# Moving the value planes of the early item list from the vector engine to GpSimd

A Trainium2 kernel in raw Bass, reviewed for correctness before it was run.

## The reference

~~~python
import numpy as np
import jax
import jax.numpy as jnp
def _softmax(x, axis=-1):
    return jax.nn.softmax(x, axis=axis)
def _gelu(x):
    return jax.nn.gelu(x, approximate=True)
def _silu(x):
    return jax.nn.silu(x)
def _sigmoid(x):
    return jax.nn.sigmoid(x)
def _layernorm(x, axis=-1, eps=1e-05):
    m = jnp.mean(x, axis=axis, keepdims=True)
    v = jnp.var(x, axis=axis, keepdims=True)
    return (x - m) / jnp.sqrt(v + eps)
def _scatter_add(tgt, idx, src, axis=0):
    return tgt.at[idx].add(src)
def _segment_sum(src, seg, n):
    return jax.ops.segment_sum(src, seg, n)
kernel_name = 'mk_prb_d1_jaxref_r8_58298f'
def setup_inputs(seed: int=0):
    np.random.seed(seed)
    _w = jnp.asarray
    def _L0_attn_setup():
        import jax, jax.numpy as jnp
        import numpy as np
        N_HEAD = 16
        key = jax.random.key(seed)
        k1, k2, k3, k4, k5 = jax.random.split(key, 5)
        B, T, C = (8, 256, 128)
        hs = C // N_HEAD
        return {'ids': jax.random.normal(k1, (B, T, C), dtype=jnp.float32), 'qkv_w': jax.random.normal(k2, (3 * hs, C), dtype=jnp.float32) * C ** (-0.5), 'qkv_b': jax.random.normal(k3, (3 * hs,), dtype=jnp.float32) * 0.02, 'proj_w': jax.random.normal(k4, (C, C), dtype=jnp.float32) * C ** (-0.5), 'proj_b': jax.random.normal(k5, (C,), dtype=jnp.float32) * 0.02}
    _L0_attn_in = _L0_attn_setup()
    def _L0_ffn_setup():
        import jax, jax.numpy as jnp
        import numpy as np
        B, T, D, FF, E, TOP_K = (4, 256, 128, 512, 8, 2)
        key = jax.random.key(seed)
        k0, k1, k2, k3 = jax.random.split(key, 4)
        x = jax.random.normal(k0, (B, T, D), dtype=jnp.float32)
        router_w = jax.random.normal(k1, (E, D), dtype=jnp.float32) * D ** (-0.5)
        w1 = jax.random.normal(k2, (E, D, FF), dtype=jnp.float32) * D ** (-0.5)
        w2 = jax.random.normal(k3, (E, FF, D), dtype=jnp.float32) * FF ** (-0.5)
        return {'x': x, 'router_w': router_w, 'w1': w1, 'w2': w2}
    _L0_ffn_in = _L0_ffn_setup()
    _d = {'L0_attn_ids': _L0_attn_in['ids'], 'L0_attn_qkv_w': _L0_attn_in['qkv_w'], 'L0_attn_qkv_b': _L0_attn_in['qkv_b'], 'L0_attn_proj_w': _L0_attn_in['proj_w'], 'L0_attn_proj_b': _L0_attn_in['proj_b'], 'L0_ffn_router_w': _L0_ffn_in['router_w'], 'L0_ffn_w1': _L0_ffn_in['w1'], 'L0_ffn_w2': _L0_ffn_in['w2']}
    _x0 = _d['L0_attn_ids']
    _d['L0_attn_ids'] = jax.random.normal(jax.random.fold_in(jax.random.key(seed), 1), (16, 256, 128), dtype=_x0.dtype)
    del _x0
    return _d
def reference(L0_attn_ids, L0_attn_qkv_w, L0_attn_qkv_b, L0_attn_proj_w, L0_attn_proj_b, L0_ffn_router_w, L0_ffn_w1, L0_ffn_w2):
    def _L0_attn_ref(ids, qkv_w, qkv_b, proj_w, proj_b):
        import jax, jax.numpy as jnp
        import numpy as np
        N_HEAD = 16
        B, T, C = ids.shape
        hs = qkv_w.shape[0] // 3
        qkv = ids @ qkv_w.T + qkv_b
        q, k, v = jnp.split(qkv, 3, axis=-1)
        wei = jnp.einsum('btd,bsd->bts', q, k)
        tril = jnp.tril(jnp.ones((T, T), dtype=bool))
        wei = jnp.where(tril, wei, jnp.float32(0.0))
        out_h = jnp.einsum('bts,bsd->btd', wei, v)
        out = jnp.tile(out_h, (1, 1, N_HEAD))
        return out @ proj_w.T + proj_b
    def _L0_ffn_ref(x, router_w, w1, w2):
        import jax, jax.numpy as jnp
        import numpy as np
        B, T, D, FF, E, TOP_K = (4, 256, 128, 512, 8, 2)
        b, t, d = x.shape
        e, k = (router_w.shape[0], TOP_K)
        xf = x.reshape(-1, d)
        n = xf.shape[0]
        logits = xf @ router_w.T
        topv, topi = jax.lax.top_k(logits, k)
        topw = jax.nn.softmax(topv.astype(jnp.float32), axis=-1).astype(x.dtype)
        idx_flat = topi.reshape(-1)
        w_flat = topw.reshape(-1)
        sort_idx = jnp.argsort(idx_flat)
        src = jnp.repeat(jnp.arange(n), k)
        rev = src[sort_idx]
        sw = w_flat[sort_idx]
        perm = xf[rev]
        chunks = perm.reshape(e, n * k // e, d)
        h = jax.nn.gelu(jnp.einsum('ecd,edf->ecf', chunks, w1), approximate=False)
        y = jnp.einsum('ecf,efd->ecd', h, w2).reshape(n * k, d)
        y = y * sw[:, None]
        out = jnp.zeros((n, d), dtype=x.dtype).at[rev].add(y)
        return out.reshape(b, t, d)
    x = L0_attn_ids
    xn = _layernorm(x, axis=-1)
    x = x + _L0_attn_ref(xn, L0_attn_qkv_w, L0_attn_qkv_b, L0_attn_proj_w, L0_attn_proj_b) + _L0_ffn_ref(xn, L0_ffn_router_w, L0_ffn_w1, L0_ffn_w2)
    return x
_drawn_inputs = setup_inputs
def setup_inputs(seed=0):
    import zlib
    import numpy as np
    out = dict(_drawn_inputs(seed))
    spreads = {}
    factors = {'L0_attn_proj_b': 198.065,
     'L0_ffn_router_w': 8.0,
     'L0_ffn_w1': 7.826,
     'L0_ffn_w2': 7.146,
     'L0_attn_qkv_b': 2.726}
    for name, (base, spread) in spreads.items():
        noise = np.random.default_rng([zlib.crc32(name.encode()), seed]).standard_normal(out[name].shape)
        drawn = base * np.exp(spread * noise) if base else spread * noise
        out[name] = jnp.asarray(drawn.astype(out[name].dtype))
    for name, factor in factors.items():
        out[name] = (out[name] * factor).astype(out[name].dtype)
    return out
~~~

## The kernel before

This version passed the check below.

~~~python
from contextlib import ExitStack
import concourse.bass as bass
from concourse import mybir
ALU = mybir.AluOpType
ACT = mybir.ActivationFunctionType
AX = mybir.AxisListType
F32 = mybir.dt.float32
BF16 = mybir.dt.bfloat16
I32 = mybir.dt.int32
U32 = mybir.dt.uint32
P = 128
EPS = 1e-5
FILL = -3.0e38
class Steps:
    def __init__(self, engine, semaphore):
        self.engine, self.semaphore, self.count, self.base = engine, semaphore, 0, 0
    def end(self, instruction):
        instruction.then_inc(self.semaphore, 1)
        self.count += 1
    def settle(self):
        self.engine.wait_ge(self.semaphore, self.base + self.count)
def layer_program(nc, ids, qkv_w, qkv_b, proj_w, proj_b, router_w, w1, w2, out):
    B, T, D = ids.shape
    HS = qkv_w.shape[0] // 3
    NH = D // HS
    KROW, VROW, RROW = 32, 64, 72
    ROWS = RROW + router_w.shape[0]
    E, _, FF = w1.shape
    N = B * T
    NT = N // P
    TG = 4
    NG = NT // TG
    ITEMS = 2 * NT
    CT = ITEMS // E
    HALF = 512
    HT = HALF // P
    PLACES = 2 * N // P
    EARLY = 2 * CT
    RAMP = 16
    BANKS = 4
    HOTS = ITEMS // 4
    FC = FF // P
    BT = T // P
    PAIRS = B // 2
    assert D == P and T == 2 * P and NG == E and PAIRS == NG and B == 2 * E
    assert CT * P == 2 * HALF and HS == 8 and E == 8
    x_rows = ids.rearrange("b t d -> (b t) d").rearrange("(i p) d -> p i d", p=P)
    out_rows = out.rearrange("b t d -> (b t) d").rearrange("(i p) d -> p i d", p=P)
    xn_dram = nc.dram_tensor("xn_scratch", [N, D], F32).ap()
    xn_rows = xn_dram.rearrange("(i p) d -> p i d", p=P)
    y_dram = nc.dram_tensor("y_scratch", [2 * N, D], F32).ap()
    y_rows = y_dram.rearrange("(k i p) d -> p k i d", k=2, p=P)
    w1_rows = w1.rearrange("e d f -> d e f")
    w2_rows = w2.rearrange("e (c p) d -> p e c d", p=P)
    with ExitStack() as ctx:
        def sb(name, shape, dt=F32):
            return ctx.enter_context(nc.sbuf_tensor(name, shape, dt))
        def sem(name):
            return ctx.enter_context(nc.semaphore(name))
        bank = [ctx.enter_context(nc.psum_tensor(f"bank{n}", [P, 512], F32)) for n in range(8)]
        turn_ps, mid_ps, y_ps, back_ps = bank[0:2], bank[2:4], bank[4:6], bank[6:8]
        x_all = sb("x_all", [P, NT, D])
        base = sb("base", [P, NT, D])
        qkv_t = sb("qkv_t", [P, N])
        logits = sb("logits", [P, NT, E])
        stats = sb("stats", [P, 2, TG, 6])
        mv = sb("mv", [P, 2, TG, 2])
        eps = sb("eps", [P, TG])
        var_eps = sb("var_eps", [P, 2, TG])
        power = sb("power", [P, TG])
        rstd = sb("rstd", [P, 2, TG])
        xn = sb("xn", [P, 2, TG, D])
        xn_t = sb("xn_t", [P, 2, TG * P])
        w_in = sb("w_in", [P, D])
        w_in_t = sb("w_in_t", [P, P])
        in_bias = sb("in_bias", [P, 1])
        proj_in = sb("proj_in", [P, D])
        proj_sum = sb("proj_sum", [P, HS])
        proj_t = sb("proj_t", [P, D])
        out_bias = sb("out_bias", [P, D])
        ident = sb("ident", [P, P])
        not_before = sb("not_before", [P, P], BF16)
        ones = sb("ones", [P, P], BF16)
        lane = sb("lane", [P, 1])
        item_tile = sb("item_tile", [P, ITEMS], BF16)
        prefer = sb("prefer", [P, E])
        best = sb("best", [P, 2, NT])
        hit = sb("hit", [P, 2, NT, E])
        hit_rank = sb("hit_rank", [P, NT])
        choice = sb("choice", [P, 2, NT, E])
        rest = sb("rest", [P, NT, E])
        chosen = sb("chosen", [P, E * NT], BF16)
        through = sb("through", [P, E * NT])
        place = sb("place", [P, E * NT])
        zeros = sb("zeros", [P, E * NT])
        pos = sb("pos", [P, ITEMS])
        pos_i = sb("pos_i", [P, ITEMS], I32)
        lo_i = sb("lo_i", [P, ITEMS], I32)
        hi_i = sb("hi_i", [P, ITEMS], I32)
        lo = sb("lo", [P, ITEMS], BF16)
        hi = sb("hi", [P, ITEMS], BF16)
        late = sb("late", [P, 2 * NT * D])
        y_in = late[:].rearrange("p (k i d) -> p k i d", k=2, i=NT)
        ramp = late[:, 0:P * ITEMS // 2].bitcast(BF16).rearrange("p (h j) -> p h j", j=ITEMS)
        lo_hot = late[:, P * ITEMS // 2:P * ITEMS].bitcast(BF16).rearrange("p (h j) -> p h j", j=ITEMS)
        hi_hot = sb("hi_hot", [P, PLACES, ITEMS], BF16)
        hi_val = sb("hi_val", [P, 2, PLACES, ITEMS], BF16)
        part = sb("part", [P, 2, PLACES])
        item = sb("item", [P, PLACES])
        second = sb("second", [P, PLACES])
        item_u = sb("item_u", [P, PLACES], U32)
        token_u = sb("token_u", [P, PLACES], U32)
        gap = sb("gap", [P, NT])
        weight = sb("weight", [P, 2, NT])
        wsum = sb("wsum", [P, NT])
        w1_s = [sb(f"w1_s{s}", [P, FF]) for s in range(2)]
        w2_s = [sb(f"w2_s{s}", [P, FC, D]) for s in range(2)]
        token_s = [sb(f"token_s{s}", [P, CT], U32) for s in range(2)]
        item_s = [sb(f"item_s{s}", [P, CT], U32) for s in range(2)]
        rows_s = [sb(f"rows_s{s}", [P, CT, D]) for s in range(2)]
        rows_t = sb("rows_t", [P, 2, HALF])
        mid = sb("mid", [P, 2, FC, HALF])
        y_s = [sb(f"y_s{s}", [P, CT, D]) for s in range(2)]
        k_s = [sb(f"k_s{s}", [P, 2 * T]) for s in range(2)]
        v_s = [sb(f"v_s{s}", [P, 2 * T]) for s in range(2)]
        vp_s = [sb(f"vp_s{s}", [P, 2 * BT, D]) for s in range(2)]
        wei_s = [[sb(f"wei_s{s}{a}", [P, 3 * P]) for a in range(2)] for s in range(2)]
        x_in = [sem(f"x_in{g}") for g in range(NG)]
        x_ready = sem("x_ready")
        w_in_zero = sem("w_in_zero")
        bias_zero = sem("bias_zero")
        w_in_in = sem("w_in_in")
        small_in = sem("small_in")
        proj_loaded = sem("proj_loaded")
        consts = sem("consts")
        pool_step = sem("pool_step")
        dve_step = sem("dve_step")
        held = sem("held")
        mv_ready = sem("mv_ready")
        var_ready = sem("var_ready")
        rstd_ready = sem("rstd_ready")
        xn_ready = sem("xn_ready")
        xn_stored = [sem(f"xn_stored{s}") for s in range(2)]
        w_in_turned = sem("w_in_turned")
        w_in_ready = sem("w_in_ready")
        proj_summed = sem("proj_summed")
        proj_turned = sem("proj_turned")
        proj_ready = sem("proj_ready")
        xn_turned = sem("xn_turned")
        xn_t_ready = sem("xn_t_ready")
        logits_done = sem("logits_done")
        logits_ready = sem("logits_ready")
        qkv_done = sem("qkv_done")
        qkv_ready = sem("qkv_ready")
        kv_in = [sem(f"kv_in{s}") for s in range(2)]
        chosen_ready = sem("chosen_ready")
        counted = sem("counted")
        gap_ready = sem("gap_ready")
        gap_exp = sem("gap_exp")
        hot_ready = sem("hot_ready")
        listed = sem("listed")
        list_ready = sem("list_ready")
        w_loaded = [sem(f"w_loaded{s}") for s in range(2)]
        gathered = [[sem(f"gathered{s}{c}") for c in range(2)] for s in range(2)]
        tokens_ready = sem("tokens_ready")
        items_ready = sem("items_ready")
        scattered = [sem(f"scattered{s}") for s in range(2)]
        rows_turned = sem("rows_turned")
        rows_t_ready = sem("rows_t_ready")
        mid_done = sem("mid_done")
        mid_ready = sem("mid_ready")
        y_done = sem("y_done")
        y_ready = sem("y_ready")
        y_free = sem("y_free")
        ramp_start = sem("ramp_start")
        kv_zero = sem("kv_zero")
        proj_zero = sem("proj_zero")
        wei_done = sem("wei_done")
        wei_out = sem("wei_out")
        wei_ready = sem("wei_ready")
        vp_done = sem("vp_done")
        vp_ready = sem("vp_ready")
        att_done = sem("att_done")
        att_out = sem("att_out")
        x_added = sem("x_added")
        scaled = sem("scaled")
        weights_ready = sem("weights_ready")
        out_bias_in = sem("out_bias_in")
        second_added = sem("second_added")
        combined = sem("combined")
        last_combined = sem("last_combined")
        out_stored = sem("out_stored")
        block = ctx.enter_context(nc.Block())
        @block.sync
        def _(sp):
            for g in range(NG // 2):
                sp.dma_start(x_all[:, g * TG:(g + 1) * TG, :], x_rows[:, g * TG:(g + 1) * TG, :]).then_inc(x_in[g], 16)
            def keys_values(i, p):
                at = i * (2 * T)
                sp.dma_start(k_s[p][0:HS, :], qkv_t[KROW:KROW + HS, bass.ds(at, 2 * T)]).then_inc(kv_in[p], 16)
                sp.dma_start(v_s[p][0:HS, :], qkv_t[VROW:VROW + HS, bass.ds(at, 2 * T)]).then_inc(kv_in[p], 16)
            for s in range(2):
                sp.sem_inc(xn_stored[s], 16)
            AHEAD = 5
            for g in range(-AHEAD, NG):
                if g + AHEAD < NG:
                    sp.wait_ge(x_in[g + AHEAD], 16)
                    sp.sem_inc(x_ready, 1)
                if g >= 0:
                    sp.wait_ge(xn_ready, g + 1)
                    sp.dma_start(xn_rows[:, g * TG:(g + 1) * TG, :], xn[:, g % 2, :, :]).then_inc(xn_stored[g % 2], 16)
                if g == 3:
                    sp.wait_ge(kv_zero, 4)
                if g in (3, 4):
                    sp.wait_ge(qkv_ready, g - 2)
                    keys_values(g - 3, g - 3)
            for s in range(2):
                sp.dma_start(w1_s[s][:], w1_rows[:, s, :]).then_inc(w_loaded[s], 16)
                sp.dma_start(w2_s[s][:], w2_rows[:, s, :, :]).then_inc(w_loaded[s], 16)
            sp.wait_ge(qkv_ready, NG)
            with sp.Fori(1, PAIRS // 2) as j:
                for p in range(2):
                    sp.wait_ge(vp_done, j * 2 + (p - 1))
                    keys_values(j * 2 + p, p)
            with sp.Fori(0, E // 2 - 1) as it:
                for s in range(2):
                    e = it * 2 + (2 + s)
                    sp.wait_ge(y_done, it * (2 * CT) + (s + 1) * CT)
                    sp.dma_start(w1_s[s][:], w1_rows[:, bass.ds(e, 1), :]).then_inc(w_loaded[s], 16)
                    sp.dma_start(w2_s[s][:], w2_rows[:, bass.ds(e, 1), :, :]).then_inc(w_loaded[s], 16)
            for s in range(2):
                sp.wait_ge(scattered[s], 16 * CT * E // 2)
            for g in range(NG):
                for k in range(2):
                    sp.dma_start(y_in[:, k, g * TG:(g + 1) * TG, :],
                                 y_rows[:, k, g * TG:(g + 1) * TG, :]).then_inc(x_in[g], 16)
            for g in range(NG):
                if g < NG - 1:
                    sp.wait_ge(combined, g + 1)
                else:
                    sp.wait_ge(last_combined, 1)
                sp.dma_start(out_rows[:, g * TG:(g + 1) * TG, :], base[:, g * TG:(g + 1) * TG, :]).then_inc(out_stored, 16)
            sp.wait_ge(out_stored, 16 * NG)
        @block.gpsimd
        def _(pool):
            step = Steps(pool, pool_step)
            nc.gpsimd.memset(w_in[:], 0.0).then_inc(w_in_zero, 1)
            nc.gpsimd.memset(in_bias[:], 0.0).then_inc(bias_zero, 1)
            nc.gpsimd.memset(power[:], -0.5)
            nc.gpsimd.memset(eps[:], EPS)
            step.end(nc.gpsimd.memset(ident[:], 0.0))
            step.settle()
            nc.gpsimd.affine_select(out=ident[:], in_=ident[:], compare_op=ALU.not_equal, fill=1.0, base=0,
                                    pattern=[[-1, P]], channel_multiplier=1).then_inc(consts, 1)
            nc.gpsimd.iota(ramp[:, 0:RAMP, :], [[1, RAMP], [0, ITEMS]], base=0, channel_multiplier=0,
                           allow_small_or_imprecise_dtypes=True).then_inc(ramp_start, 1)
            for s in range(2):
                nc.gpsimd.memset(k_s[s][:], 0.0).then_inc(kv_zero, 1)
                nc.gpsimd.memset(v_s[s][:], 0.0).then_inc(kv_zero, 1)
            nc.gpsimd.memset(proj_t[:], 0.0).then_inc(proj_zero, 1)
            with pool.Fori(0, NG // 2) as it:
                for s in range(2):
                    g = it * 2 + s
                    pool.wait_ge(mv_ready, g + 1)
                    nc.gpsimd.tensor_tensor(var_eps[:, s, :], mv[:, s, :, 1], eps[:], ALU.add).then_inc(var_ready, 1)
                    pool.wait_ge(var_ready, g + 1)
                    nc.gpsimd.tensor_tensor(rstd[:, s, :], var_eps[:, s, :], power[:], ALU.pow).then_inc(rstd_ready, 1)
            nc.gpsimd.memset(not_before[:], -1.0)
            nc.gpsimd.memset(ones[:], 1.0)
            nc.gpsimd.memset(zeros[:], 0.0)
            nc.gpsimd.iota(item_tile[:], [[1, ITEMS]], base=0, channel_multiplier=0, allow_small_or_imprecise_dtypes=True)
            nc.gpsimd.iota(lane[:], [[0, 1]], base=0, channel_multiplier=1, allow_small_or_imprecise_dtypes=True)
            step.end(nc.gpsimd.iota(prefer[:], [[-1, E]], base=E, channel_multiplier=0,
                                    allow_small_or_imprecise_dtypes=True))
            step.settle()
            nc.gpsimd.affine_select(out=not_before[:], in_=not_before[:], compare_op=ALU.is_ge, fill=0.0,
                                    base=0, pattern=[[-1, P]], channel_multiplier=1).then_inc(consts, 1)
            def mask(i, p):
                for a in range(2):
                    pool.wait_ge(wei_out, i * 2 + (a + 1))
                    pool.sem_inc(held, 1)
                    diagonal = wei_s[p][a][:].rearrange("p (b t) -> p b t", t=P)[:, 0:3:2, :]
                    nc.gpsimd.affine_select(out=diagonal, in_=diagonal, compare_op=ALU.is_ge, fill=0.0, base=0,
                                            pattern=[[0, 2], [1, P]], channel_multiplier=-1).then_inc(wei_ready, 1)
            with pool.Fori(0, 2) as j:
                for p in range(2):
                    mask(j * 2 + p, p)
            mask(PAIRS - 4, 0)
            pool.sem_inc(y_free, 2)
            def take_tokens(e):
                pool.wait_ge(tokens_ready, e + 1)
                pool.sem_inc(held, 1)
            def gather(s, first=0, end=CT):
                for t in range(first, end):
                    nc.gpsimd.indirect_dma_start(
                        out=rows_s[s][:, t, :], out_offset=None, in_=xn_dram,
                        in_offset=bass.IndirectOffsetOnAxis(ap=token_s[s][:, t:t + 1], axis=0),
                    ).then_inc(gathered[s][t // HT], 16)
            def scatter(e, s, wait_tiles=(HT, HT)):
                pool.wait_ge(items_ready, e + 1)
                t = 0
                for count in wait_tiles:
                    pool.wait_ge(y_ready, e * CT + (t + count + BANKS))
                    pool.sem_inc(held, 1)
                    for t in range(t, t + count):
                        nc.gpsimd.indirect_dma_start(
                            out=y_dram, out_offset=bass.IndirectOffsetOnAxis(ap=item_s[s][:, t:t + 1], axis=0),
                            in_=y_s[s][:, t, :], in_offset=None,
                        ).then_inc(scattered[s], 16)
                    t += 1
            for s in range(2):
                pool.wait_ge(xn_stored[s], 16 * (NG // 2 + 1))
            take_tokens(0)
            gather(0, 0, 2)
            mask(PAIRS - 3, 1)
            gather(0, 2)
            take_tokens(1)
            mask(PAIRS - 2, 0)
            gather(1, 0, 3)
            mask(PAIRS - 1, 1)
            gather(1, 3)
            def exchange(e, s):
                take_tokens(e + 2)
                gather(s)
            def confirm(s, count):
                pool.wait_ge(scattered[s], count * (16 * CT))
                pool.sem_inc(y_free, 1)
            exchange(0, 0)
            scatter(0, 0)
            with pool.Fori(0, (E - 4) // 2) as it:
                for s in (1, 0):
                    e = it * 2 + (2 - s)
                    exchange(e, s)
                    confirm(1 - s, it + 1)
                    scatter(e, s)
            exchange(E - 3, 1)
            confirm(0, E // 2 - 1)
            scatter(E - 3, 1)
            confirm(1, E // 2 - 1)
            scatter(E - 2, 0)
            scatter(E - 1, 1, (1,) * CT)
            for g in range(NG - 1):
                part_of_base = base[:, g * TG:(g + 1) * TG, :]
                pool.wait_ge(second_added, g + 1)
                pool.wait_ge(scaled, g + 1)
                nc.gpsimd.tensor_tensor(part_of_base, part_of_base, y_in[:, 0, g * TG:(g + 1) * TG, :],
                                        ALU.add).then_inc(combined, 1)
        @block.scalar
        def _(act):
            act.wait_ge(w_in_zero, 1)
            act.dma_start(w_in[0:HS, :], qkv_w[0:HS, :]).then_inc(w_in_in, 16)
            act.dma_start(w_in[KROW:KROW + HS, :], qkv_w[HS:2 * HS, :]).then_inc(w_in_in, 16)
            act.dma_start(w_in[VROW:VROW + HS, :], qkv_w[2 * HS:3 * HS, :]).then_inc(w_in_in, 16)
            act.dma_start(w_in[RROW:ROWS, :], router_w).then_inc(w_in_in, 16)
            for g in range(NG // 2, NG):
                act.dma_start(x_all[:, g * TG:(g + 1) * TG, :], x_rows[:, g * TG:(g + 1) * TG, :]).then_inc(x_in[g], 16)
            act.wait_ge(bias_zero, 1)
            act.dma_start(in_bias[0:HS, :], qkv_b[0:HS].unsqueeze(1)).then_inc(small_in, 16)
            act.dma_start(in_bias[KROW:KROW + HS, :], qkv_b[HS:2 * HS].unsqueeze(1)).then_inc(small_in, 16)
            act.dma_start(in_bias[VROW:VROW + HS, :], qkv_b[2 * HS:3 * HS].unsqueeze(1)).then_inc(small_in, 16)
            act.sem_inc(att_out, 2)
            def xn_t_out(g, s):
                act.wait_ge(xn_turned, g + 3)
                nc.scalar.copy(xn_t[:, s, :], turn_ps[s][:]).then_inc(xn_t_ready, 1)
            def logits_out(g, s):
                act.wait_ge(logits_done, g + 1)
                nc.scalar.copy(logits[:, bass.ds(g * TG, TG), :],
                               y_ps[s][:, 0:TG * E].rearrange("p (t c) -> p t c", t=TG)).then_inc(logits_ready, 1)
            def qkv_out(g, s):
                act.wait_ge(qkv_done, g + 1)
                nc.scalar.activation(qkv_t[:, bass.ds(g * (TG * P), TG * P)], mid_ps[s][:],
                                     ACT.Identity, bias=in_bias[:, 0:1]).then_inc(qkv_ready, 1)
            act.wait_ge(w_in_turned, 1)
            nc.scalar.copy(w_in_t[:], mid_ps[0][:, 0:P]).then_inc(w_in_ready, 1)
            xn_t_out(0, 0)
            act.dma_start(proj_in[:], proj_w).then_inc(proj_loaded, 16)
            act.dma_start(out_bias[:], proj_b.unsqueeze(0).to_broadcast([P, D])).then_inc(out_bias_in, 16)
            act.wait_ge(small_in, 48)
            with act.Fori(0, NG // 2 - 1) as it:
                for s in range(2):
                    g = it * 2 + s
                    xn_t_out(g + 1, 1 - s)
                    logits_out(g, s)
                    qkv_out(g, s)
            xn_t_out(NG - 1, 1)
            for g in (NG - 2, NG - 1):
                logits_out(g, g % 2)
            for g in (NG - 2, NG - 1):
                qkv_out(g, g % 2)
            act.wait_ge(proj_turned, 1)
            act.wait_ge(proj_zero, 1)
            nc.scalar.copy(proj_t[0:HS, :], back_ps[0][0:HS, 0:P]).then_inc(proj_ready, 1)
            def scores_out(i, p):
                for a in range(2):
                    act.wait_ge(wei_done, i * 2 + (a + 1))
                    nc.scalar.copy(wei_s[p][a][:], turn_ps[a][:, 0:3 * P]).then_inc(wei_out, 1)
            def values_out(i, p):
                act.wait_ge(vp_done, i + 1)
                nc.scalar.copy(vp_s[p][:].rearrange("p t d -> p (t d)"), mid_ps[p][:]).then_inc(vp_ready, 1)
            def attention_out(i, p):
                for a in range(2):
                    act.wait_ge(att_done, i * 2 + (a + 1))
                    nc.scalar.copy(base[:, bass.ds(i * (2 * BT) + a * BT, BT), :],
                                   y_ps[a][:, 0:BT * D].rearrange("p (t d) -> p t d", t=BT)).then_inc(att_out, 1)
            scores_out(0, 0)
            values_out(0, 0)
            with act.Fori(0, PAIRS // 2 - 1) as j:
                for p in range(2):
                    i = j * 2 + p
                    scores_out(i + 1, 1 - p)
                    values_out(i + 1, 1 - p)
                    attention_out(i, p)
            scores_out(PAIRS - 1, 1)
            values_out(PAIRS - 1, 1)
            attention_out(PAIRS - 2, 0)
            act.sem_inc(mid_ready, 2)
            with act.Fori(0, E) as e:
                for c in range(2):
                    for f in range(FC):
                        act.wait_ge(mid_done, e * (2 * FC) + (c * FC + f + 1))
                        nc.scalar.activation(mid[:, c, f, :], mid_ps[f % 2][:], ACT.Gelu).then_inc(mid_ready, 1)
            act.wait_ge(gap_ready, 1)
            nc.scalar.activation(gap[:], gap[:], ACT.Exp).then_inc(gap_exp, 1)
            act.wait_ge(weights_ready, 1)
            for g in range(NG):
                act.wait_ge(x_in[g], 48)
                for i in range(g * TG, (g + 1) * TG):
                    last = nc.scalar.activation(y_in[:, 0, i, :], y_in[:, 0, i, :], ACT.Copy, scale=weight[:, 0, i:i + 1])
                last.then_inc(scaled, 1)
        @block.vector
        def _(dve):
            step = Steps(dve, dve_step)
            def statistics(g, s):
                dve.wait_ge(x_ready, g + 1)
                for t in range(TG):
                    nc.vector.bn_stats(stats[:, s, t, :], x_all[:, bass.ds(g * TG + t, 1), :].squeeze(1))
                dve.drain()
                for t in range(TG):
                    last = nc.vector.bn_aggr(mv[:, s, t, :], stats[:, s, t, :])
                last.then_inc(mv_ready, 1)
            def normalise(g, s, it):
                dve.wait_ge(rstd_ready, g + 1)
                dve.wait_ge(xn_stored[s], it * 16 + 16)
                dve.wait_ge(xn_turned, g + 1)
                for t in range(TG):
                    last = nc.vector.tensor_scalar(xn[:, s, t, :], x_all[:, bass.ds(g * TG + t, 1), :].squeeze(1),
                                                   mv[:, s, t, 0:1], rstd[:, s, t:t + 1], ALU.subtract, ALU.mult)
                last.then_inc(xn_ready, 1)
            statistics(0, 0)
            with dve.Fori(0, NG // 2 - 1) as it:
                for s in range(2):
                    g = it * 2 + s
                    statistics(g + 1, 1 - s)
                    normalise(g, s, it)
            dve.wait_ge(proj_loaded, 16)
            nc.vector.tensor_reduce(proj_sum[:], proj_in[:].rearrange("c (h d) -> c d h", h=NH), AX.X,
                                    ALU.add).then_inc(proj_summed, 1)
            statistics(NG - 1, 1)
            normalise(NG - 2, 0, NG // 2 - 1)
            normalise(NG - 1, 1, NG // 2 - 1)
            dve.wait_ge(ramp_start, 1)
            n = RAMP
            while n < P:
                step.end(nc.vector.tensor_scalar(ramp[:, n:2 * n, :], ramp[:, 0:n, :], float(n), None, ALU.add))
                step.settle()
                n *= 2
            dve.wait_ge(consts, 2)
            dve.wait_ge(logits_ready, NG)
            per_token = [P, NT, E]
            for k, left in enumerate((logits[:], rest[:])):
                step.end(nc.vector.tensor_reduce(best[:, k, :], left, AX.X, ALU.max))
                step.settle()
                step.end(nc.vector.tensor_tensor(hit[:, k, :, :], left,
                                                 best[:, k, :].unsqueeze(2).to_broadcast(per_token), ALU.is_equal))
                step.settle()
                step.end(nc.vector.tensor_tensor(hit[:, k, :, :], hit[:, k, :, :],
                                                 prefer[:].unsqueeze(1).to_broadcast(per_token), ALU.mult))
                step.settle()
                step.end(nc.vector.tensor_reduce(hit_rank[:], hit[:, k, :, :], AX.X, ALU.max))
                step.settle()
                step.end(nc.vector.tensor_tensor(choice[:, k, :, :], hit[:, k, :, :],
                                                 hit_rank[:].unsqueeze(2).to_broadcast(per_token), ALU.is_equal))
                step.settle()
                if k == 0:
                    step.end(nc.vector.scalar_tensor_tensor(rest[:], choice[:, 0, :, :], FILL, logits[:], ALU.mult,
                                                            ALU.add))
                    step.settle()
            nc.vector.tensor_tensor(chosen[:].rearrange("p (e i) -> p i e", e=E), choice[:, 0, :, :],
                                    choice[:, 1, :, :], ALU.add).then_inc(chosen_ready, 1)
            nc.vector.tensor_tensor(gap[:], best[:, 1, :], best[:, 0, :], ALU.subtract).then_inc(gap_ready, 1)
            dve.wait_ge(counted, 1)
            step.end(nc.vector.tensor_tensor_scan(through[:], back_ps[1][:, 0:NT * E], zeros[:], 0.0, ALU.add, ALU.add))
            step.settle()
            step.end(nc.vector.tensor_tensor(place[:], through[:], back_ps[0][:, 0:NT * E], ALU.add))
            step.settle()
            by_expert = place[:].rearrange("p (e i) -> p i e", e=E)
            for k in range(2):
                step.end(nc.vector.tensor_tensor(hit[:, k, :, :], choice[:, k, :, :], by_expert, ALU.mult))
            step.settle()
            step.end(nc.vector.tensor_reduce(pos[:], hit[:].rearrange("p k i e -> p (k i) e"), AX.X, ALU.add))
            step.settle()
            step.end(nc.vector.tensor_copy(pos_i[:], pos[:]))
            step.settle()
            nc.vector.tensor_scalar(lo_i[:], pos_i[:], P - 1, None, ALU.bitwise_and)
            step.end(nc.vector.tensor_scalar(hi_i[:], pos_i[:], 7, None, ALU.logical_shift_right))
            step.settle()
            nc.vector.tensor_copy(lo[:], lo_i[:])
            step.end(nc.vector.tensor_copy(hi[:], hi_i[:]))
            step.settle()
            def high_parts(a, b):
                n = b - a
                hot = hi_hot[:, a:b, :]
                step.end(nc.vector.tensor_tensor(hot, ramp[:, a:b, :], hi[:].unsqueeze(1).to_broadcast([P, n, ITEMS]),
                                                 ALU.is_equal))
                step.settle()
                nc.vector.tensor_scalar(hi_val[:, 0, a:b, :], hot, lane[:, 0:1], None, ALU.mult)
                return nc.vector.tensor_tensor(hi_val[:, 1, a:b, :], hot,
                                               item_tile[:].unsqueeze(1).to_broadcast([P, n, ITEMS]), ALU.mult)
            def list_out(a, b, ps):
                n = b - a
                step.end(nc.vector.tensor_copy(part[:, :, a:b], ps[:, 0:2 * n].rearrange("p (v h) -> p v h", v=2)))
                step.settle()
                step.end(nc.vector.scalar_tensor_tensor(item[:, a:b], part[:, 1, a:b], float(P), part[:, 0, a:b],
                                                        ALU.mult, ALU.add))
                step.settle()
                nc.vector.tensor_copy(item_u[:, a:b], item[:, a:b])
                step.end(nc.vector.tensor_scalar(second[:, a:b], item[:, a:b], float(N), -float(N), ALU.is_ge, ALU.mult))
                step.settle()
                nc.vector.tensor_tensor(token_u[:, a:b], item[:, a:b], second[:, a:b], ALU.add).then_inc(list_ready, 1)
            def tokens(e, s):
                nc.vector.tensor_copy(token_s[s][:], token_u[:, bass.ds(e * CT, CT)]).then_inc(tokens_ready, 1)
            high_parts(0, EARLY)
            for first in range(0, ITEMS, HOTS):
                items = slice(first, first + HOTS)
                nc.vector.tensor_tensor(lo_hot[:, :, items], ramp[:, :, items],
                                        lo[:, items].unsqueeze(1).to_broadcast([P, P, HOTS]),
                                        ALU.is_equal).then_inc(hot_ready, 1)
            dve.wait_ge(listed, 1)
            list_out(0, EARLY, back_ps[0])
            dve.wait_ge(list_ready, 1)
            for s in range(2):
                tokens(s, s)
            high_parts(EARLY, PLACES).then_inc(hot_ready, 1)
            dve.wait_ge(listed, 2)
            list_out(EARLY, PLACES, back_ps[1])
            dve.wait_ge(list_ready, 2)
            def rows_out(e, c):
                dve.wait_ge(rows_turned, e * 2 + (c + 1))
                nc.vector.tensor_copy(rows_t[:, c, :], turn_ps[c][:]).then_inc(rows_t_ready, 1)
            def expert(e, s, more=True, more_tokens=True):
                if more_tokens:
                    tokens(e + 2, s)
                dve.wait_ge(y_free, e + 1)
                nc.vector.tensor_copy(item_s[s][:], item_u[:, bass.ds(e * CT, CT)]).then_inc(items_ready, 1)
                part_of_base = base[:, bass.ds(e * TG, TG), :]
                nc.vector.tensor_tensor(part_of_base, part_of_base, x_all[:, bass.ds(e * TG, TG), :],
                                        ALU.add).then_inc(x_added, 1)
                for c in range(2):
                    if more:
                        rows_out(e + 1, c)
                    for t in range(HT):
                        at = c * HT + t
                        dve.wait_ge(y_done, e * CT + (at + 1))
                        nc.vector.tensor_copy(y_s[s][:, at, :], bank[BANKS + at % BANKS][:, 0:D]).then_inc(y_ready, 1)
                dve.wait_ge(x_added, e + 1)
                nc.vector.tensor_tensor(part_of_base, part_of_base,
                                        out_bias[:].unsqueeze(1).to_broadcast([P, TG, D]), ALU.add)
            rows_out(0, 0)
            rows_out(0, 1)
            dve.wait_ge(att_out, B)
            for a in range(2):
                at = (PAIRS - 1) * (2 * BT) + a * BT
                dve.wait_ge(att_done, B - 1 + a)
                nc.vector.tensor_copy(base[:, at:at + BT, :],
                                      y_ps[a][:, 0:BT * D].rearrange("p (t d) -> p t d", t=BT)).then_inc(att_out, 1)
            dve.wait_ge(att_out, B + 2)
            dve.sem_inc(y_ready, BANKS)
            dve.wait_ge(out_bias_in, 16)
            with dve.Fori(0, E // 2 - 1) as it:
                for s in range(2):
                    expert(it * 2 + s, s)
            expert(E - 2, 0, more_tokens=False)
            expert(E - 1, 1, more=False, more_tokens=False)
            dve.wait_ge(gap_exp, 1)
            step.end(nc.vector.tensor_scalar(wsum[:], gap[:], 1.0, None, ALU.add))
            step.settle()
            step.end(nc.vector.reciprocal(weight[:, 0, :], wsum[:]))
            step.settle()
            nc.vector.tensor_tensor(weight[:, 1, :], gap[:], weight[:, 0, :], ALU.mult).then_inc(weights_ready, 1)
            dve.wait_ge(weights_ready, 1)
            for g in range(NG):
                part_of_base = base[:, g * TG:(g + 1) * TG, :]
                dve.wait_ge(x_in[g], 48)
                for i in range(g * TG, (g + 1) * TG):
                    last = nc.vector.scalar_tensor_tensor(base[:, i, :], y_in[:, 1, i, :], weight[:, 1, i:i + 1],
                                                          base[:, i, :], ALU.mult, ALU.add)
                if g < NG - 1:
                    last.then_inc(second_added, 1)
                else:
                    step.end(last)
                    step.settle()
                    dve.wait_ge(scaled, g + 1)
                    nc.vector.tensor_tensor(part_of_base, part_of_base, y_in[:, 0, g * TG:(g + 1) * TG, :],
                                            ALU.add).then_inc(last_combined, 1)
        @block.tensor
        def _(pe):
            pe.wait_ge(consts, 1)
            def keep_busy(count):
                with pe.Fori(0, count):
                    pe.matmul(back_ps[1][:, 0:P], ident[:], ident[:], start=True, stop=True)
            keep_busy(6)
            pe.wait_ge(w_in_in, 64)
            pe.transpose(mid_ps[0][:, 0:P], w_in[:], ident[:]).then_inc(w_in_turned, 1)
            pe.sem_inc(xn_turned, 2)
            def turn_group(g, s):
                pe.wait_ge(xn_ready, g + 1)
                for t in range(TG):
                    last = pe.transpose(turn_ps[s][:, t * P:(t + 1) * P], xn[:, s, t, :], ident[:])
                last.then_inc(xn_turned, 1)
            def router(g, s):
                pe.wait_ge(xn_t_ready, g + 1)
                for t in range(TG):
                    last = pe.matmul(y_ps[s][:, t * E:(t + 1) * E], xn_t[:, s, t * P:(t + 1) * P],
                                     w_in_t[:, RROW:ROWS], start=True, stop=True)
                last.then_inc(logits_done, 1)
            def queries_keys_values(s):
                pe.matmul(mid_ps[s][:], w_in_t[:], xn_t[:, s, :],
                          start=True, stop=True).then_inc(qkv_done, 1)
            keep_busy(8)
            turn_group(0, 0)
            pe.wait_ge(w_in_ready, 1)
            with pe.Fori(0, NG // 2 - 1) as it:
                for s in range(2):
                    g = it * 2 + s
                    turn_group(g + 1, 1 - s)
                    router(g, s)
                    queries_keys_values(s)
            turn_group(NG - 1, 1)
            router(NG - 2, 0)
            router(NG - 1, 1)
            queries_keys_values(0)
            pe.wait_ge(proj_summed, 1)
            pe.transpose(back_ps[0][0:HS, 0:P], proj_sum[:], ident[:]).then_inc(proj_turned, 1)
            queries_keys_values(1)
            def scores(i, p, j):
                pe.wait_ge(kv_in[p], j * 32 + 32)
                for a in range(2):
                    at = i * (2 * T) + a * T
                    keys = k_s[p][:, a * T:(a + 1) * T]
                    pe.matmul(turn_ps[a][:, 0:T], keys[:, 0:P], qkv_t[:, bass.ds(at, T)], start=True, stop=True)
                    pe.matmul(turn_ps[a][:, T:T + P], keys[:, P:T], qkv_t[:, bass.ds(at + P, P)],
                              start=True, stop=True).then_inc(wei_done, 1)
            def project_values(i, p):
                for t in range(2 * BT):
                    last = pe.matmul(mid_ps[p][:, t * D:(t + 1) * D], v_s[p][:, t * P:(t + 1) * P], proj_t[:],
                                     start=True, stop=True)
                last.then_inc(vp_done, 1)
            def weigh_values(i, p):
                pe.wait_ge(vp_ready, i + 1)
                for a in range(2):
                    pe.wait_ge(wei_ready, i * 2 + (a + 1))
                    pe.wait_ge(att_out, i * 2 + (a + 1))
                    wei, values = wei_s[p][a], vp_s[p]
                    pe.matmul(y_ps[a][:, 0:D], wei[:, 0:P], values[:, a * BT, :], start=True, stop=True)
                    pe.matmul(y_ps[a][:, D:2 * D], wei[:, P:T], values[:, a * BT, :], start=True, stop=False)
                    pe.matmul(y_ps[a][:, D:2 * D], wei[:, T:T + P], values[:, a * BT + 1, :],
                              start=False, stop=True).then_inc(att_done, 1)
            def attention(i, p, j):
                pe.wait_ge(wei_out, i * 2 + 2)
                scores(i + 1, 1 - p, j + p)
                project_values(i + 1, 1 - p)
                weigh_values(i, p)
            def list_items(a, b, ps):
                for t in range(ITEMS):
                    if a == 0 and t % HOTS == 0:
                        pe.wait_ge(hot_ready, t // HOTS + 1)
                    last = pe.matmul(ps[:, 0:2 * (b - a)], lo_hot[:, :, t], hi_val[:, :, a:b, t],
                                     start=t == 0, stop=t == ITEMS - 1)
                last.then_inc(listed, 1)
            scores(0, 0, 0)
            pe.wait_ge(qkv_ready, NG)
            pe.wait_ge(proj_ready, 1)
            project_values(0, 0)
            pe.wait_ge(wei_out, 2)
            scores(1, 1, 0)
            pe.wait_ge(chosen_ready, 1)
            pe.matmul(back_ps[0][:, 0:NT * E], not_before[:], chosen[:], start=True, stop=True)
            pe.matmul(back_ps[1][:, 0:NT * E], ones[:], chosen[:], start=True, stop=True).then_inc(counted, 1)
            project_values(1, 1)
            weigh_values(0, 0)
            attention(1, 1, 0)
            attention(2, 0, 1)
            list_items(0, EARLY, back_ps[0])
            with pe.Fori(1, PAIRS // 2 - 1) as j:
                attention(j * 2 + 1, 1, j)
                attention(j * 2 + 2, 0, j + 1)
            pe.wait_ge(hot_ready, ITEMS // HOTS + 1)
            list_items(EARLY, PLACES, back_ps[1])
            def turn_rows(e, s, c, it):
                pe.wait_ge(gathered[s][c], it * (16 * HT) + 16 * HT)
                for t in range(HT):
                    last = pe.transpose(turn_ps[c][:, t * P:(t + 1) * P], rows_s[s][:, c * HT + t, :], ident[:])
                last.then_inc(rows_turned, 1)
            def up(e, s, c):
                pe.wait_ge(rows_t_ready, e * 2 + (c + 1))
                for f in range(FC):
                    pe.wait_ge(mid_ready, e * (2 * FC) + (FC * c + f + 1))
                    pe.matmul(mid_ps[f % 2][:], w1_s[s][:, f * P:(f + 1) * P], rows_t[:, c, :],
                              start=True, stop=True).then_inc(mid_done, 1)
            def down(e, s, c):
                pe.wait_ge(mid_ready, e * (2 * FC) + (FC * (c + 1) + 2))
                for t in range(HT):
                    at = c * HT + t
                    pe.wait_ge(y_ready, e * CT + (at + 1))
                    for f in range(FC):
                        last = pe.matmul(bank[BANKS + at % BANKS][:, 0:D], mid[:, c, f, t * P:(t + 1) * P],
                                         w2_s[s][:, f, :], start=f == 0, stop=f == FC - 1)
                    last.then_inc(y_done, 1)
            def expert(e, s, it, more):
                pe.wait_ge(w_loaded[s], it * 32 + 32)
                for c in range(2):
                    up(e, s, c)
                    if more:
                        turn_rows(e + 1, 1 - s, c, it + s)
                for c in range(2):
                    down(e, s, c)
            pe.wait_ge(wei_out, 2 * PAIRS)
            for c in range(2):
                turn_rows(0, 0, c, 0)
            weigh_values(PAIRS - 1, 1)
            with pe.Fori(0, E // 2 - 1) as it:
                for s in range(2):
                    expert(it * 2 + s, s, it, True)
            expert(E - 2, 0, E // 2 - 1, True)
            expert(E - 1, 1, E // 2 - 1, False)
_INS = ["L0_attn_ids", "L0_attn_qkv_w", "L0_attn_qkv_b", "L0_attn_proj_w", "L0_attn_proj_b",
        "L0_ffn_router_w", "L0_ffn_w1", "L0_ffn_w2"]
def kernel(**inputs):
    import numpy as np
    import concourse.bacc as bacc
    from concourse.bass_utils import run_bass_kernel_spmd
    nc = bacc.Bacc("TRN2", target_bir_lowering=False, num_devices=1)
    arrays, args = {}, []
    for name in _INS:
        a = np.ascontiguousarray(inputs[name])
        arrays[f"in_{name}"] = a
        args.append(nc.dram_tensor(f"in_{name}", a.shape, mybir.dt.from_np(a.dtype), kind="ExternalInput").ap())
    shape = inputs["L0_attn_ids"].shape
    result = nc.dram_tensor("out_rows", shape, F32, kind="ExternalOutput").ap()
    layer_program(nc, *args, result)
    run = run_bass_kernel_spmd(nc, [arrays], core_ids=[0])
    return run.results[0]["out_rows"]
~~~

## The change

The first 16 places of the sorted item list need a one-hot plane multiplied by the lane number and by the item tile number before TensorE can sum them. The change leaves the comparison on VectorE and moves the two multiplies to GpSimd, between the third and fourth attention masks, so that VectorE can go straight on to the low one-hot planes. A bf16 lane table, `lane_b`, replaces the per-partition scalar for this part. Two new semaphores carry the hand-over from VectorE to GpSimd and from GpSimd to TensorE.

~~~diff
--- before.py
+++ after.py
@@ -80,8 +80,9 @@
         out_bias = sb("out_bias", [P, D])
         ident = sb("ident", [P, P])
         not_before = sb("not_before", [P, P], BF16)
         ones = sb("ones", [P, P], BF16)
+        lane_b = sb("lane_b", [P, EARLY], BF16)
         lane = sb("lane", [P, 1])
         item_tile = sb("item_tile", [P, ITEMS], BF16)
         prefer = sb("prefer", [P, E])
         best = sb("best", [P, 2, NT])
@@ -156,8 +157,10 @@
         chosen_ready = sem("chosen_ready")
         counted = sem("counted")
         gap_ready = sem("gap_ready")
         gap_exp = sem("gap_exp")
+        high_hot = sem("high_hot")
+        high_ready = sem("high_ready")
         hot_ready = sem("hot_ready")
         listed = sem("listed")
         list_ready = sem("list_ready")
         w_loaded = [sem(f"w_loaded{s}") for s in range(2)]
@@ -268,8 +271,9 @@
             nc.gpsimd.memset(not_before[:], -1.0)
             nc.gpsimd.memset(ones[:], 1.0)
             nc.gpsimd.memset(zeros[:], 0.0)
             nc.gpsimd.iota(item_tile[:], [[1, ITEMS]], base=0, channel_multiplier=0, allow_small_or_imprecise_dtypes=True)
+            nc.gpsimd.iota(lane_b[:], [[0, EARLY]], base=0, channel_multiplier=1, allow_small_or_imprecise_dtypes=True)
             nc.gpsimd.iota(lane[:], [[0, 1]], base=0, channel_multiplier=1, allow_small_or_imprecise_dtypes=True)
             step.end(nc.gpsimd.iota(prefer[:], [[-1, E]], base=E, channel_multiplier=0,
                                     allow_small_or_imprecise_dtypes=True))
             step.settle()
@@ -281,11 +285,18 @@
                     pool.sem_inc(held, 1)
                     diagonal = wei_s[p][a][:].rearrange("p (b t) -> p b t", t=P)[:, 0:3:2, :]
                     nc.gpsimd.affine_select(out=diagonal, in_=diagonal, compare_op=ALU.is_ge, fill=0.0, base=0,
                                             pattern=[[0, 2], [1, P]], channel_multiplier=-1).then_inc(wei_ready, 1)
-            with pool.Fori(0, 2) as j:
-                for p in range(2):
-                    mask(j * 2 + p, p)
+            for i in range(3):
+                mask(i, i % 2)
+            pool.wait_ge(high_hot, 1)
+            hot = hi_hot[:, 0:EARLY, :]
+            nc.gpsimd.tensor_tensor(hi_val[:, 0, 0:EARLY, :], hot,
+                                    lane_b[:].unsqueeze(2).to_broadcast([P, EARLY, ITEMS]), ALU.mult)
+            nc.gpsimd.tensor_tensor(hi_val[:, 1, 0:EARLY, :], hot,
+                                    item_tile[:].unsqueeze(1).to_broadcast([P, EARLY, ITEMS]),
+                                    ALU.mult).then_inc(high_ready, 1)
+            mask(3, 1)
             mask(PAIRS - 4, 0)
             pool.sem_inc(y_free, 2)
             def take_tokens(e):
                 pool.wait_ge(tokens_ready, e + 1)
@@ -509,8 +520,11 @@
             step.settle()
             def high_parts(a, b):
                 n = b - a
                 hot = hi_hot[:, a:b, :]
+                if a == 0:
+                    return nc.vector.tensor_tensor(hot, ramp[:, a:b, :], hi[:].unsqueeze(1).to_broadcast([P, n, ITEMS]),
+                                                   ALU.is_equal).then_inc(high_hot, 1)
                 step.end(nc.vector.tensor_tensor(hot, ramp[:, a:b, :], hi[:].unsqueeze(1).to_broadcast([P, n, ITEMS]),
                                                  ALU.is_equal))
                 step.settle()
                 nc.vector.tensor_scalar(hi_val[:, 0, a:b, :], hot, lane[:, 0:1], None, ALU.mult)
@@ -689,8 +703,9 @@
             project_values(1, 1)
             weigh_values(0, 0)
             attention(1, 1, 0)
             attention(2, 0, 1)
+            pe.wait_ge(high_ready, 1)
             list_items(0, EARLY, back_ps[0])
             with pe.Fori(1, PAIRS // 2 - 1) as j:
                 attention(j * 2 + 1, 1, j)
                 attention(j * 2 + 2, 0, j + 1)
~~~

## The check

The check is the build for the chip, then a run in the instruction-level simulator with its race detector on. The run must end, and the outputs must be finite and agree with the reference within bounds. The ways it can end:

A. it passes
B. a data race: two accesses to the same memory (SBUF, PSUM or DRAM) that nothing orders, a PSUM bank conflict among them
C. a semaphore race: a wait that different increments can meet, or an increment or clear that is not ordered with a wait and can change what the wait sees
D. deadlock or hang: instructions wait on each other for ever, whether the build finds the cycle, the simulator stops, or the run times out
E. NaN or inf turns up in an output or on the way
F. wrong values: finite, but they differ from the reference by more than the check allows
G. a read of memory that was never written or still holds another tile's data, or an access out of bounds
H. the build refuses the kernel: no space, an operand or instruction that the hardware rules do not allow, or a check of the builder such as low-precision accumulation
I. the chip stops the program with an error

## The review, before the run

Sizes: N = 4096, NT = 32, ITEMS = 64, PLACES = 64, EARLY = 16, HOTS = 16, PAIRS = 8.

**Deadlock from the new waits (riskiest).** GpSimd now blocks at `pool.wait_ge(high_hot, 1)` after masks 0 to 2. VectorE reaches that increment after `counted`. TensorE posts `counted` after `scores(0)`, `project_values(0)`, `scores(1)` and `chosen_ready`, none of which waits on a mask.

TensorE blocks at `pe.wait_ge(high_ready, 1)` after `attention(2, 0, 1)`. By then `weigh_values` has run for pairs 0, 1 and 2 and needs `wei_ready` up to 6. Three masks give exactly 3 × 2 = 6, all before GpSimd's wait.

Mask 2 needs `wei_out` 6, which comes from `scores(2)` inside `attention(1, 1, 0)`, before the list. Mask 3 is first needed (`wei_ready` 8) by `attention(3, ...)`, after the list, and GpSimd issues it after `high_ready`. Had mask 2 been placed after the multiplies, this would hang. As written there is no cycle.

VectorE waits for `listed` 1 only after posting `high_hot` and all four early `hot_ready` increments. `take_tokens(0)` comes later on GpSimd.

**hi_hot.** VectorE writes `[:, 0:16, :]` and increments `high_hot` on that instruction. Both multiplies follow the wait in GpSimd order. VectorE's later write covers `[:, 16:64, :]`, which is disjoint.

**hi_val.** GpSimd writes both early planes, elements 0–1023 and 4096–5119. The increment sits on the second multiply. The kernel already relies on a later GpSimd instruction's increment covering earlier ones: `eps` and `power` are covered by the `ident` step, and `lane` and `item_tile` by `consts`. TensorE waits for `high_ready` before reading `hi_val[:, :, a:b, t]`. VectorE's writes of places 16–63 follow `listed` 1 and touch other bytes.

**lane_b and item_tile.** Both iotas stand before `step.end(nc.gpsimd.iota(prefer...))` and its `settle`, so they are complete long before the multiplies. Each Q7 core reads only its own partitions' elementwise data, and the second multiply does not read the first one's output.

**Removed settle in `high_parts(0, EARLY)`.** VectorE no longer reads `hot` in this branch. The `lo_hot` compares read `ramp` and `lo`, both settled earlier. `Steps` counts in Python, so one fewer `end` also lowers later targets. `high_parts(EARLY, PLACES)` keeps its own settle and still returns the instruction that carries the fifth `hot_ready`.

**PSUM.** `list_items(0, EARLY, back_ps[0])` still waits for `hot_ready` 1 before its first matmul. That follows VectorE's settled read of `back_ps[0]` for `place`. The banks have the same users as before.

**Semaphores.** `high_hot` and `high_ready` each have one increment and one wait for 1, so no other increment can meet them. Unrolling the mask loop keeps the order 0, 1, 2, 3, 4 and the buffers 0, 1, 0, 1, 0. `wei_ready` totals are unchanged.

**Shapes and dtypes.** `lane_b[:].unsqueeze(2).to_broadcast([P, EARLY, ITEMS])` is [128, 16, 64], matching `hot` and the output slice. All operands are bf16 in SBUF. GpSimd touches no PSUM here, and the kernel already runs `tensor_tensor` on that engine in fp32.

**Numerics.** Lane numbers up to 127 and tile numbers up to 63 are exact in bf16, and so are their products with 0 or 1. The iota `[[0, EARLY]]` with `channel_multiplier=1` gives p in every column, the same value as the old `lane` scalar.

**Space.** `lane_b` adds 32 bytes per partition. The tensors sum to about 191 KiB, under the roughly 208 KiB usable per partition that the Trainium skill's SBUF page states for trn2. The two extra semaphores leave the total below the 256 on the core, of which some are reserved.

**Speed only.** A two-input VectorE compare from SBUF contends with GpSimd reads for the shared port, which costs time and not correctness.

The least trusted place is the single `high_ready` increment covering two GpSimd writes. The established `eps`/`power` and `consts` patterns close it. Next is the build's acceptance of a bf16 broadcast multiply on GpSimd, for which no listed rule is broken.

Chances: A 0.93, B 0.02, C 0.01, D 0.01, E 0.003, F 0.01, G 0.004, H 0.01, I 0.003.

Forecast: A

## The result

The version passed the check.

## Which parts matter

Each of these was run through the same check:

- the change without its part at lines 285 to 287 (from `with pool.Fori(0, 2) as j:`) of the kernel before: deadlocked ("DeadlockException: Deadlock detected! / simulate(): machine quiescent with 18 timeline(s) still parked — deadlock: /   core 0 I-1255: parked on SemWait { wait: SyncWait { sync_type: semaphore, id: 144, ant_name: Some("listed"), wait_mode: sem_ge_imm, wait_value: Some(1), wait_reg: None }, receive_overhead_ns: 7 }")
- the change without its part at lines 513 to 513 (from `step.end(nc.vector.tensor_tensor(hot, ramp[:, a:b, :], hi[:].unsqueeze`) of the kernel before: deadlocked ("DeadlockException: Deadlock detected! / simulate(): machine quiescent with 20 timeline(s) still parked — deadlock: /   core 0 I-1250: parked on SemWait { wait: SyncWait { sync_type: semaphore, id: 144, ant_name: Some("listed"), wait_mode: sem_ge_imm, wait_value: Some(1), wait_reg: None }, receive_overhead_ns: 7 }")

## Why

The change moves two multiplies to GpSimd and makes a chain of three engines: VectorE, then GpSimd, then TensorE. The version passed with the race detector on. The two runs with a part left out show that, with the rest of the change in place, both producers of the chain (VectorE's and GpSimd's parts) are needed.

**Code order.**
- VectorE runs `high_parts(0, EARLY)`, posts four `hot_ready`, then stops at `dve.wait_ge(listed, 1)`.
- TensorE runs `attention(2, 0, 1)`, then `pe.wait_ge(high_ready, 1)`, then `list_items(0, EARLY, back_ps[0])`, which posts `listed`.
- GpSimd runs masks 0 to 2, then `pool.wait_ge(high_hot, 1)`, the two multiplies with `high_ready`, then `mask(3, 1)` and mask 4.

**Without the GpSimd part.** GpSimd keeps its old mask loop and nothing increments `high_ready`. TensorE stays at that wait, so `listed` is never posted. The tool reports a wait parked on "listed" with wait value 1, which in the code is VectorE's. By the code GpSimd stops too: mask 4 needs `wei_out` 9, from `scores(4)`, which TensorE issues after the list.

**Without the VectorE part.** VectorE does its own multiplies and never increments `high_hot`. By the code GpSimd stays after mask 2 and TensorE at `high_ready`. The tool shows the same parked wait on `listed`.

**Why the full chain has no cycle.** VectorE's last wait on another engine before the increment is `dve.wait_ge(counted, 1)`. TensorE posts `counted` before `weigh_values(0, 0)`, hence before any use of `wei_ready`. So `high_hot` never depends on a mask. TensorE needs `wei_ready` 6 to finish `weigh_values` for pairs 0 to 2, and masks 0 to 2 give 3 × 2 = 6. `mask(3, 1)` is first needed in `attention(3, ...)`, after the list.

The slip to avoid is putting the multiplies after mask 4. GpSimd would then wait for `wei_out` 9 while TensorE waited for `high_ready`. This was not run.

**`hi_hot` and `hi_val`.** The compare carries `.then_inc(high_hot, 1)` itself, and both GpSimd reads follow the wait. Both multiplies precede the increment on the second one, and TensorE reads after `pe.wait_ge(high_ready, 1)`. Without that TensorE wait, `hot_ready` would order VectorE's low planes but not GpSimd's writes, leaving a race. This was not run. VectorE's later writes cover places 16 to 63 only.

**The dropped settle.** In the early branch VectorE no longer reads `hot`, so no wait is needed there. The following compares read `ramp` and `lo`, made ready before the last settle. `Steps` counts its ends in Python, so later targets fall by one with the missing end.

**Values.** The `lane_b` iota gives p in all 16 columns, as the old `lane` scalar did. Values up to 127 are exact in bf16, and the other factor is 0 or 1. The check passed on values.

**Not settled.** No run isolates the single increment over two GpSimd writes, the place among the masks, the missing settle or `lane_b`. No timing is shown, so whether the move gains speed is unknown.

## On a chip

On a chip, `high_ready` rides on the second of two GpSimd multiplies, so it must imply that the first one's writes have landed on all eight cores. The skill's GPSIMD page says that an instruction completes when every core's writes have landed and that a core starts the next instruction after its own share, but it does not state this two-write case. The SBUF page says that of a VectorE op with two SBUF inputs and a GpSimd op that reads SBUF, the second to issue waits until the first finishes; that costs time only, and no time on a chip is shown.

## The review in hindsight

The review forecast A and was right. The deciding step was the count "Three masks give exactly 3 × 2 = 6, all before GpSimd's wait", together with the trace that `counted` is posted after work "none of which waits on a mask". The two left-out runs agree with its picture of the hand-over: leaving out either producer parks a wait on `listed`, which by the code is VectorE's, behind TensorE's list.

One sentence is wrong: "Had mask 2 been placed after the multiplies, this would hang." GpSimd would wait only for `high_hot`. VectorE posts that after `counted`, which TensorE posts before `weigh_values(0, 0)`. GpSimd would therefore pass, run the multiplies and then mask 2, while TensorE waited in `weigh_values` for pair 2. That gives a delay and no cycle (not run). The review's own trace of `counted` already showed this. The limit lies on the other side: the multiplies may not come after mask 4, whose `wei_out` 9 needs `scores(4)`, issued after the list. The slip did not touch the forecast.

Naming the one increment over two GpSimd writes as the least trusted place was sound. The review called it closed by pointing to patterns that the passing kernel already used; that speaks for the check, and on a chip it stays open.

## What to carry to other kernels

When work moves to another engine, list the new waits in each engine's code order and check that every increment can be reached without passing the wait it releases. Here, leaving out either producer of the two-step hand-over ended in a deadlock, and the parked wait shown was on a third semaphore, `listed`. So when reading a deadlock report, follow the parked wait back through the engine that should post it. When a step is placed among existing ones in an in-order engine, work out both limits: what must come before it and what must not.
